# A change to a kernel

A Trainium2 kernel in raw Bass. Each change is traced through the code before it is run; then its result is given, and at the end why.

## The inputs

From the reference program:

~~~python
kernel_name = 'mk_adaln_d2_jaxref_r8_f9ac0c'
~~~

The reference program's inputs, by name, type and shape:

~~~text
L0_attn_J: float32 [4, 1024, 128]
L0_attn_W_Q: float32 [128, 128]
L0_attn_W_K: float32 [128, 128]
L0_attn_gamma: float32 [128]
L0_attn_beta: float32 [128]
L0_ffn_gate_w: float32 [8, 128]
L0_ffn_gate_b: float32 [8]
L0_ffn_w1: float32 [8, 128, 512]
L0_ffn_b1: float32 [8, 512]
L0_ffn_w2: float32 [8, 512, 128]
L0_ffn_b2: float32 [8, 128]
L0_c: float32 [4, 128]
L0_wmod: float32 [128, 768]
L1_attn_W_emb: float32 [2048, 128]
L1_attn_W_anchor: float32 [64, 64]
L1_attn_W_out: float32 [128, 1024]
L1_attn_b_out: float32 [128]
L1_ffn_w1_w: float32 [512, 128]
L1_ffn_w1_s: float32 [512]
L1_ffn_w2_w: float32 [512, 128]
L1_ffn_w2_s: float32 [512]
L1_ffn_h1_w: float32 [512, 512]
L1_ffn_h1_s: float32 [512]
L1_ffn_h2_w: float32 [512, 512]
L1_ffn_h2_s: float32 [512]
L1_ffn_w3_w: float32 [128, 512]
L1_ffn_w3_s: float32 [128]
L1_c: float32 [4, 128]
L1_wmod: float32 [128, 768]
~~~

## The kernel

This version passes the check below. Parts that the changes do not touch are left out, as marked.

~~~python
import itertools
from contextlib import ExitStack
import concourse.bass as bass
from concourse import mybir
ALU = mybir.AluOpType
ACT = mybir.ActivationFunctionType
F32 = mybir.dt.float32
F32R = mybir.dt.float32r
I32 = mybir.dt.int32
U32 = mybir.dt.uint32
X = mybir.AxisListType.X
B, N, D = 4, 1024, 128
T = N // 128
G, GT = 2, 4
GW = GT * 128
E, HC = 8, 4
# ... lines 17 to 22 left out
NT = (B * N * TOP_K + E * (GW - 1)) // GW
DUMMY = E * REGION
NCOL = 9
C1A0, SA0, C1B0, SB0, GA1, GABO, C1B1, SB1, GBS3 = range(NCOL)
NROW = 5
R_GG, R_GBETA, R_GB0, R_C1A1, R_SA1 = range(NROW)
# ... lines 29 to 33 left out
    def __init__(self, sem, jobs, by=1):
        self.sem, self.jobs, self.by = sem, list(jobs), by
        self.at = {job: i for i, job in enumerate(self.jobs)}
# ... lines 37 to 43 left out
    def raise_(self, job):
        assert self.jobs[self.raised % len(self.jobs)] == job, (job, self.jobs[self.raised % len(self.jobs)])
        self.raised += 1
        return self.sem, self.by
class Once:
    def __init__(self, sem, jobs):
        self.sem, self.jobs = sem, list(jobs)
        self.at = {job: i for i, job in enumerate(self.jobs)}
        self.raised = 0
    def done(self, job):
        return self.sem, self.at[job] + 1
    def raise_(self, job):
        assert self.jobs[self.raised] == job, (job, self.jobs[self.raised])
        self.raised += 1
        return self.sem, 1
def build(nc, ins, out):
    ctx = ExitStack()
    with ctx:
        def sb(name, shape, dt=F32):
            return ctx.enter_context(nc.sbuf_tensor(name, shape, dt))
        def sem(name):
            return ctx.enter_context(nc.semaphore(name))
        def f(ap):
            return ap.bitcast(F32)
        xa = sb("xa", [128, B, T, 128])
# ... lines 69 to 74 left out
        onehot = sb("onehot", [32, 1024], F32R)
        rows = sb("rows", [128, B, NROW, 128])
        modt = sb("modt", [128, B, NCOL])
        ident = sb("ident", [128, 128])
        wwt = sb("wwt", [128, 128])
        ltri = sb("ltri", [128, 128], F32R)
        ones_r = sb("ones_r", [128, 128], F32R)
# ... lines 82 to 86 left out
        fs = sb("fs", [128, 4 * HC + 1])
        neghalf = sb("neghalf", [128, T])
        jv = sb("jv", [128, 32])
# ... lines 90 to 102 left out
        pad = sb("pad", [128, 1])
# ... lines 104 to 107 left out
        bout = sb("bout", [128, 1])
        stats = sb("stats", [128, T, 6])
        LNS = ("L0a", "L0i", "L0b", "L1a", "L1b")
        mv = {k: sb(f"mv_{k}", [128, T, 2]) for k in LNS}
        ve = {k: sb(f"ve_{k}", [128, T]) for k in LNS}
        rs = {k: sb(f"rs_{k}", [128, B, T]) for k in LNS}
        nmr = {k: sb(f"nmr_{k}", [128, B, T]) for k in ("L0a", "L0b")}
        silu = sb("silu", [128, 8])
        gs = sb("gs", [128, 128])
        pmean = sb("pmean", [128, 1])
# ... lines 118 to 138 left out
        def at(name, kb, shape, dt=F32):
            return nc.alloc_sbuf_tensor_at(name, shape, dt, offset=arena_at + kb * 1024)
# ... lines 141 to 146 left out
        raw = [at(f"raw{i}", 24 * i, [128, 2, 2, 512]) for i in range(2)]
# ... lines 148 to 152 left out
        oh_f = at("oh_f", 48, [32, 1024])
# ... lines 154 to 159 left out
        pm = at("pm", 76, [128, 2, 128])
        pcat = at("pcat", 77, [128, 2, 128])
        zb = at("zb", 80, [128, 2, T, 128])
        h1T = at("h1T", 88, [128, 2, G, GW])
        h1 = at("h1", 96, [128, 2, T, 128])
        wm = at("wm", 80, [128, 2, 768])
        mod = at("mod", 88, [128, 2, 6, 128])
        all_rows = at("all_rows", 96, [128, NROW, 128])
# ... lines 168 to 173 stand in the diff
        yT = at("yT", 90, [128, 2, GW])
        ended = at("ended", 72, [128, NT, E])
        ended_at = at("ended_at", 79, [128, NT, E])
        mpick = at("mpick", 73, [128, NT, HC, E])
# ... lines 178 to 188 left out
        ps = ctx.enter_context(nc.psum_tensor("ps", [128, 8, 512], F32))
        scratch = nc.dram_tensor("rows_by_batch", (B, NROW * 128), F32, kind="Internal").ap()
# ... lines 191 to 193 left out
        gs2, ts, cs, bs, tiles_ = range(G), range(T), range(HC), range(B), range(NT)
        bgs = [(b, g) for b in bs for g in gs2]
        l_mod, l_mod1, l_ln, l_small, l_rows, l_rows1, l_scr, l_ffn, l_emb, l_dummy, l_pad = (sem(n) for n in
            ("mod_loaded", "mod1_loaded", "gamma_beta_loaded", "small_loaded", "rows_loaded", "rows1_loaded", "rows_written",
             "ffn_loaded", "emb_loaded", "dummy_written", "pads_written"))
        l_x = [sem(f"x_loaded{b}") for b in bs]
        l_w = [sem(f"w_loaded{q}") for q in range(4)]
# ... lines 201 to 208 stand in the diff
        pe_zT, pe_h0 = Once(sem("pe_zT"), bgs), Once(sem("pe_h0"), bgs)
        pe_gram, pe_P = Once(sem("pe_gram"), bs), Once(sem("pe_P"), bs)
# ... lines 211 to 223 stand in the diff
        dve_gt, dve_gap, dve_sel, dve_w = (Once(sem(n), bs) for n in ("dve_gt", "dve_gap", "dve_sel", "dve_w"))
        dve_rank, dve_pos = Once(sem("dve_rank"), bs), Once(sem("dve_pos"), bs)
        dve_tot, dve_meta, dve_ypos = Once(sem("dve_tot"), bs), sem("dve_meta"), sem("dve_ypos")
# ... lines 227 to 230 left out
        mp_x, mp_f, mp_s, mp_y = (Once(sem(n), o) for n, o in
                                  (("mp_x", tiles_), ("mp_f", jcs), ("mp_s", tiles_), ("mp_y", tiles_)))
        ma_hi, ma_gelu, ma_y = (Once(sem(n), o) for n, o in (("ma_hi", tiles_), ("ma_gelu", jcs), ("ma_y", tiles_)))
        md_lo, md_split, md_y = (Once(sem(n), o) for n, o in (("md_lo", tiles_), ("md_split", jcs), ("md_y", tiles_)))
# ... lines 235 to 240 left out
        pe_logits = Events(sem("pe_logits"), ts)
        pe_maxT = Events(sem("pe_maxT"), ts)
        pe_shift = Events(sem("pe_shift"), ts)
        pe_z = Events(sem("pe_z"), ts)
        pe_attnT = Events(sem("pe_attnT"), [(t, h) for t in ts for h in range(2)])
# ... lines 246 to 255 left out
        act_maxT = Events(sem("act_maxT"), ts)
        act_exp = Events(sem("act_exp"), ts)
        act_attnT = Events(sem("act_attnT"), [(t, h) for t in ts for h in range(2)])
# ... lines 259 to 274 left out
        dve_max = Events(sem("dve_max"), ts)
        dve_rec = Events(sem("dve_rec"), ts)
# ... lines 277 to 286 left out
        every = [v for i, v in enumerate(every) if v not in every[:i] and v not in ln_events] + ln_events
# ... lines 288 to 290 left out
                    (1, "h2"): (pe_ffn, (1, "h1", 3))}
        ffn_outs = [j for o in ffn_order for j in ffn_jobs(*o)]
# ... lines 293 to 298 stand in the diff
        L1_PARTS = [(fab, 0, 1024), (fh1, 1024, 2048), (fh2, 3072, 2048), (fy, 5120, 512)]
        def hset(s):
            return hid[:, s] if s < 2 else hidc[:, 0]
        def col(j, b):
            return modt[:, b, j:j + 1]
        def over_tiles(row, b, n):
            return rows[:, b, row, :].unsqueeze(1).broadcast_to([128, n, 128])
# ... lines 306 to 309 left out
        def _(sp):
            def load(dst, src, s):
                sp.dma_start(dst, src).then_inc(s, 16)
            for ev in every:
                sp.sem_inc(ev.sem, ev.credit())
# ... lines 315 to 320 left out
            for dst, src in [(wkq[:, 0, :], ins["W_K"]), (wkq[:, 1, :], ins["W_Q"]), (gatew[:, :], ins["gate_w"]),
                             (bout[:, :], ins["b_out"]), (fs[:, :], ins["scales"]), (b1[:, :], ins["b1"]),
                             (b2[:, :], ins["b2"]), (gateb[:, :], ins["gate_b"].partition_broadcast(128))]:
                load(dst, src, l_small)
            for b in range(1, B):
                load(xa[:, b], by_tile(ins["x"][b]), l_x[b])
            def expert_weights(q):
# ... lines 328 to 339 stand in the diff
            for q in range(4):
                sp.wait_ge(w_lo[q], 2)
                load(wsplit[2 * q:2 * q + 2].rearrange("e p n -> p e n"),
# ... lines 343 to 345 left out
            sp.wait_ge(w_stored[2], 16)
            load(ffn_raw[:, :], ins["ffn"], l_ffn)
            sp.wait_ge(dve_meta, 1)
            sp.nop(nofuse=True)
            row = sp.alloc_register("row")
# ... lines 351 to 354 left out
            def weights(j):
                sp.reg_load(which, expert[0:1, j:j + 1])
                load(f(wbuf[:, j % 3]).rearrange("p w s n -> p (w s n)"),
                     wsplit[bass.ds(sp.snap(which), 1)].rearrange("o p n -> p (o n)"), m_w[j % 3])
# ... lines 359 to 361 left out
            def store_y(j):
                sp.wait_ge(*md_y.done(j))
                load(ydisp[j * GW:(j + 1) * GW, :].rearrange("(p i) d -> p i d", i=GT), ysb[:, j % 2], y_stored[j % 2])
            for q in range(4):
                sp.wait_ge(w_stored[q], 16)
            sp.wait_ge(dve_ypos, 1)
            for j in range(3):
                weights(j)
            sp.wait_ge(l_dummy, 16)
            sp.wait_ge(l_pad, E * 16)
            for b in bs:
                sp.wait_ge(scattered[b], TOP_K * T * 16)
# ... lines 374 to 378 left out
            for j in tiles_:
                if j >= 2:
                    store_y(j - 2)
                if j + 3 < NT:
                    sp.wait_ge(*mp_x.done(j))
                    tile_rows(j + 3)
                    sp.wait_ge(*mp_s.done(j))
# ... lines 386 to 388 left out
            for b in bs:
                for g in gs2:
                    sp.wait_ge(*dve_res.now(("F", g), b))
                    load(by_tile(out[b])[:, g * GT:(g + 1) * GT, :], xb[:, b % 2, g * GT:(g + 1) * GT, :],
                         out_stored[b % 2][g])
            for i in range(2):
                for g in gs2:
                    sp.wait_ge(out_stored[i][g], 16 * B // 2)
        @block.gpsimd
        def _(pool):
            gp = nc.gpsimd
            gp.memset(ident[:, :], 0.0).then_inc(u_pool, 1)
            gp.memset(ones[:, :], 1.0).then_inc(u_pool, 1)
            gp.memset(ones_f[:, :], 1.0).then_inc(u_pool, 1)
            gp.memset(neghalf[:, :], -0.5).then_inc(u_pool, 1)
            gp.memset(oh_f[:, :], 0.0).then_inc(u_pool, 1)
# ... lines 405 to 414 left out
            gp.memset(zeros[:, :, :], 0.0).then_inc(u_pool, 1)
            def rstd(k, b):
                pool.wait_ge(*dve_var[k].done(b))
                gp.tensor_tensor(rs[k][:, b, :], ve[k][:, :], neghalf[:, :], ALU.pow)\
                    .then_inc(*pool_rs[k].raise_(b))
            def scatter(b, part):
                pool.wait_ge(*act_h1.done((b, 1)))
                pool.wait_ge(*dve_pos.done(b))
                for t in part:
# ... lines 424 to 436 stand in the diff
                    if b and (t, k) == (g * GT, 0):
                        pool.wait_ge(*dve_comb.now(g, b - 1))
                    gp.indirect_dma_start(yb[:, k, t, :], None, ydisp,
# ... lines 440 to 445 left out
            def modulate(g, b):
                pool.wait_ge(*norm["L1a"].now(g, b))
                h = hn[:, g * GT:(g + 1) * GT, :]
                gp.tensor_tensor(h, h, over_tiles(R_C1A1, b, GT), ALU.mult).then_inc(*pool_mul.raise_(g))
                pool.wait_ge(*pool_mul.now(g, b))
                gp.tensor_tensor(h, h, over_tiles(R_SA1, b, GT), ALU.add).then_inc(*pool_h.raise_(g))
# ... lines 452 to 459 left out
            for b in bs:
                more = b + 1 < B
# ... lines 462 to 469 left out
                for t in range(1, T):
# ... lines 471 to 475 left out
                    gp.tensor_tensor(asum, asum, ring[:, 2 * (t % 2):2 * (t % 2) + 2, :]
                                     .rearrange("p a n -> p (a n)"), ALU.add).then_inc(*pool_asum.raise_(t))
# ... lines 478 to 486 left out
                if more:
                    pool.wait_ge(*dve_split.now((1, "ab", HC - 1), b))
# ... lines 489 to 491 left out
        def _(act):
            sc = nc.scalar
            def copy(dst, src, scale=1.0):
                return sc.activation(dst, src, ACT.Copy, scale=scale)
# ... lines 496 to 499 left out
            def from_psum(bank, dst, ev, job, func=ACT.Copy, **kw):
                sc.activation(dst, ps[:, bank, :], func, **kw).then_inc(*ev.raise_(job))
            def expert_hi(q):
                act.wait_ge(l_w[q], 32)
                if q >= 2:
                    act.wait_ge(w_stored[q - 2], 16)
                copy(parts[q % 2][:, :, :, :, :].rearrange("p e w s n -> p w e s n")[:, :, :, 0, :], raw[q % 2][:, :, :, :])\
# ... lines 507 to 513 stand in the diff
                        last.then_inc(*ev.raise_((b, t // GT)))
            def z_made(b):
                if b >= 2:
                    act.wait_ge(*pe_zT.done((b - 2, 1)))
                normalize("L0a", xa[:, b], z[:, b % 2], b, act_z)
# ... lines 519 to 522 left out
            def h0T_out(b, g):
                act.wait_ge(*pe_zT.done((b, g)))
                if b >= 2:
                    act.wait_ge(*pe_jn.done((b - 2, 1)))
                from_psum(z_bank(b, g), h0T[:, b % 2, g, :], act_h0T, (b, g), ACT.Identity, scale=col(C1A0, b), bias=col(SA0, b))
            def h0_out(b, g):
                act.wait_ge(*pe_h0.done((b, g)))
                if b:
                    act.wait_ge(*pe_gram.done(b - 1))
                from_psum(z_bank(b, g), h0[:, g * GT:(g + 1) * GT, :].rearrange("p t d -> p (t d)"), act_h0, (b, g))
            def gram_out(b):
                act.wait_ge(*pe_gram.done(b))
                if b:
                    act.wait_ge(*pe_P.done(b - 1))
                copy(gs[:, :], ps[:, 1, 0:128]).then_inc(*act_gs.raise_(b))
            def h1T_out(b, g):
                act.wait_ge(*pe_zbT.done((b, g)))
                if b >= 2:
                    act.wait_ge(*pe_gate.done(b - 2))
                    act.wait_ge(*pe_h1.done((b - 2, 1)))
                from_psum(7, h1T[:, b % 2, g, :], act_h1T, (b, g), ACT.Identity, scale=col(C1B0, b), bias=col(SB0, b))
            def h1_out(b, g):
                act.wait_ge(*pe_h1.done((b, g)))
                if b >= 2:
                    act.wait_ge(scattered[b - 2], TOP_K * T * 16)
                from_psum(7, h1[:, b % 2, g * GT:(g + 1) * GT, :].rearrange("p t d -> p (t d)"), act_h1, (b, g))
            def tanh(b):
                act.wait_ge(*dve_gap.done(b))
# ... lines 551 to 556 stand in the diff
            load_table(ACT.Tanh)
            def first_half(b):
                for g in gs2:
# ... lines 560 to 593 stand in the diff
            def x_hi(j):
                act.wait_ge(*mp_x.done(j))
                if j >= 2:
                    act.wait_ge(*mp_f.done((j - 2, HC - 1)))
# ... lines 598 to 643 left out
            def hidden(g, part, b, midway=None):
                dst = hset(sets[g, part])
# ... lines 646 to 699 left out
            for b in bs:
                more = b + 1 < B
# ... lines 702 to 757 left out
        def _(dve):
            v = nc.vector
            flat = "p a n -> p (a n)"
            first, second = [sem("dve_chain_a"), 0], [sem("dve_chain_b"), 0]
            chains = {"setup": first, "rows": first, "experts": first, **{b: second for b in bs}}
            def settle(own, ins_):
                chain = chains[own]
                chain[1] += 1
                ins_.then_inc(chain[0], 1)
                dve.wait_ge(chain[0], chain[1])
# ... lines 768 to 779 left out
            def split(own, dst_hi, dst_lo, src, ev, job):
                settle(own, v.tensor_copy(dst_hi, src))
                v.tensor_tensor(dst_lo, src, f(dst_hi), ALU.subtract).then_inc(*ev.raise_(job))
# ... lines 783 to 786 left out
            def over_j(ap, n=E):
                return ap.unsqueeze(1).broadcast_to([128, NT, n])
            def inverse_root(k, b):
                own, y, v_ = "rows", rs[k][:, b, :], ve[k][:, :]
                dve.wait_ge(*dve_var[k].done(b))
                settle(own, v.tensor_scalar(y.bitcast(I32), v_.bitcast(I32), -0.5, ROOT_BITS, ALU.mult, ALU.add))
                for _ in range(3):
# ... lines 794 to 802 stand in the diff
            def minus_mean(k, b):
                if b < POOL_ROOTS[k]:
                    dve.wait_ge(*pool_rs[k].done(b))
                v.scalar_tensor_tensor(nmr[k][:, b, :], mv[k][:, :, 0], -1.0, rs[k][:, b, :], ALU.mult, ALU.mult)\
                    .then_inc(*dve_nmr[k].raise_(b))
            def centred(b):
                own = "rows"
                dve.wait_ge(*pe_P.done(b))
                if b >= 2:
                    dve.wait_ge(*pe_jn.done((b - 2, 1)))
                v.scalar_tensor_tensor(pm[:, b % 2, :], ps[:, 1, 128:256], D ** -0.5, ident[:, :], ALU.mult, ALU.add)\
                    .then_inc(*dve_pm.raise_(b))
# ... lines 815 to 823 stand in the diff
            def inner_stats(b):
                for g in gs2:
# ... lines 826 to 832 stand in the diff
                        last = v.scalar_tensor_tensor(xa[:, b, t, :], jn(t, 4), rs["L0i"][:, b, t:t + 1], xa[:, b, t, :],
                                                      ALU.mult, ALU.add)
                    last.then_inc(*dve_x1.raise_((b, g)))
                dve.wait_ge(*dve_x1.done((b, 1)))
            def second_stats(b):
                v.memset(pad[:, :], 0.0)
                norm_stats("rows", "L0b", 0, [xa[:, b, t, :] for t in ts]).then_inc(*dve_var["L0b"].raise_(b))
            def choose(b):
                own = "rows"
                dve.wait_ge(*pe_gate.done(b))
                v.tensor_tensor(gt[:, :, :], ps[:, 6, GATES].rearrange("p (t e) -> p t e", t=T), over_t(gateb[:, :]),
                                ALU.add).then_inc(*dve_gt.raise_(b))
                dve.wait_ge(*dve_gt.done(b))
                settle(own, v.tensor_reduce(best[:, 0, :], gt[:, :, :], X, ALU.max))
                for k, src in enumerate((gt, g2)):
# ... lines 848 to 851 left out
                    if k == 0:
# ... lines 853 to 856 left out
                        v.tensor_tensor(gap[:, :], best[:, 0, :], best[:, 2, :], ALU.subtract).then_inc(*dve_gap.raise_(b))
                v.tensor_tensor(sel[:, :, :], chosen[:, b, 0], chosen[:, b, 1], ALU.add).then_inc(*dve_sel.raise_(b))
                dve.wait_ge(*dve_sel.done(b))
            def totals(b):
                settle("rows", v.tensor_reduce(tsum[:, :], f(sel[:, :, :]).rearrange("p t e -> p e t"), X, ALU.add))
                dve.wait_ge(*pe_rank.done(b))
                v.tensor_tensor(tot[:, :], f(tot[:, :]), tsum[:, :], ALU.add).then_inc(*dve_tot.raise_(b))
            def weights(b):
                dve.wait_ge(*act_th.done(b))
                v.tensor_scalar(wgt[:, b, 0, :], th[:, :], 0.5, 0.5, ALU.mult, ALU.add)
                v.tensor_scalar(wgt[:, b, 1, :], th[:, :], -0.5, 0.5, ALU.mult, ALU.add).then_inc(*dve_w.raise_(b))
            def positions(b):
                own = "rows"
                dve.wait_ge(*pe_rank.done(b))
                v.tensor_tensor(rank[:, :, :], ps[:, 6, RANKS].rearrange("p (t e) -> p t e", t=T), over_t(erow[:, :]),
                                ALU.add).then_inc(*dve_rank.raise_(b))
                dve.wait_ge(*dve_rank.done(b))
                settle(own, v.tensor_tensor(place[:, :, :, :], chosen[:, b],
                                            rank[:, :, :].unsqueeze(1).broadcast_to([128, TOP_K, T, E]), ALU.mult))
                settle(own, v.tensor_reduce(posf[:, b], place[:, :, :, :], X, ALU.add))
                v.tensor_copy(pos[:, b], posf[:, b]).then_inc(*dve_pos.raise_(b))
            def plan_tiles():
# ... lines 879 to 909 left out
                v.tensor_reduce(b2sel[:, :], ended_at[:, :, :], X, ALU.add).then_inc(dve_meta, 1)
            def y_positions():
# ... lines 912 to 918 left out
                settle(own, v.tensor_tensor(movedf[:, :], movedf[:, :], posf[:, :, :, :].rearrange("p b k t -> p (b k t)"),
                                            ALU.add))
                v.tensor_copy(ypos[:, :, :, :].rearrange("p b k t -> p (b k t)"), movedf[:, :]).then_inc(dve_ypos, 1)
            def remainders(q, i):
                dve.wait_ge(*w_hi.done(q))
# ... lines 924 to 969 stand in the diff
            v.tensor_scalar(tot[:, :], jv[:, 0:E], 0.0, None, ALU.mult)
# ... lines 971 to 1014 stand in the diff
                w, at_, n = L1_PARTS[i]
                dve.wait_ge(*f_hi.done(i))
                v.tensor_tensor(w[:, 1, :], ffn_raw[:, at_:at_ + n], f(w[:, 0, :]), ALU.subtract).then_inc(f_lo, 1)
# ... lines 1018 to 1021 left out
            def split_expert(j, c):
# ... lines 1023 to 1026 left out
                if c in ACT_HI:
                    v.tensor_tensor(lo, ring[:, c, :], f(hi), ALU.subtract).then_inc(*md_split.raise_((j, c)))
# ... lines 1029 to 1062 left out
            def normalized(k, g, b):
                dve.wait_ge(*root[k].now(g, b))
                for i in range(GT):
                    t = g * GT + i
                    dst = hn[:, t, :] if k == "L1a" else misc[:, g, i * 128:(i + 1) * 128]
# ... lines 1068 to 1112 left out
            def hidden(g, part, b, midway=None):
                if (g, part) in set_free:
                    ev, job = set_free[g, part]
                    dve.wait_ge(*ev.now(job, b))
                dst = hset(sets[g, part])
# ... lines 1118 to 1154 left out
            settle("rows", v.tensor_reduce(flag[:, :], ps[0:1, 0, 0:128], X, ALU.max))
            settle("rows", v.tensor_scalar(flag[:, :], flag[:, :], 0.0, None, ALU.is_gt))
# ... lines 1157 to 1165 left out
            for b in bs:
                more = b + 1 < B
# ... lines 1168 to 1225 left out
        def _(pe):
            te = nc.tensor
# ... lines 1228 to 1231 left out
            def three(out_, w, x, first, last_, all_=True):
                te.matmul(out_, w(0), x(0), start=first, stop=False)
                if not all_:
                    return te.matmul(out_, w(0), x(1), start=False, stop=last_)
                te.matmul(out_, w(0), x(1), start=False, stop=False)
                return te.matmul(out_, w(1), x(0), start=False, stop=last_)
            def tiles(x, g):
                return [x[:, t, :] for t in range(g * GT, (g + 1) * GT)]
# ... lines 1240 to 1246 stand in the diff
                    pe.wait_ge(*act_h0.done((b - 1, g if b < 2 else 1)))
                transposes(z_bank(b, g), tiles(z[:, b % 2], g)).then_inc(*pe_zT.raise_((b, g)))
            def h0_back(b, g):
                pe.wait_ge(*act_h0T.done((b, g if b < 2 else 1)))
                if g and b >= 2:
                    pe.wait_ge(*act_h0.done((b, 0)))
                transposes(z_bank(b, g), quarters(h0T[:, b % 2, g, :])).then_inc(*pe_h0.raise_((b, g)))
            def gram(b):
                if b:
                    pe.wait_ge(*dve_pm.done(b - 1))
                for g in gs2:
                    pe.wait_ge(*act_h0.done((b, g)))
                    for t in range(g * GT, (g + 1) * GT):
                        last = te.matmul(ps[:, 1, 0:128], h0[:, t, :], h0[:, t, :], start=t == 0, stop=t == T - 1)
                last.then_inc(*pe_gram.raise_(b))
            def product(b):
                pe.wait_ge(*act_gs.done(b))
                te.matmul(ps[:, 1, 128:256], wwt[:, :], gs[:, :], start=True, stop=True).then_inc(*pe_P.raise_(b))
            def first_half(b):
                for g in gs2:
                    z_transposed(b, g)
                for g in gs2:
                    h0_back(b, g)
                gram(b)
                product(b)
# ... lines 1272 to 1276 left out
            def jn_raw(b):
                pe.wait_ge(*dve_pm.done(b))
                if b:
                    pe.wait_ge(*dve_var["L0i"].done(b - 1))
                for g in gs2:
                    rows_times(b, 2, pm[:, b % 2, :], g, pe_raw)
            def jn_centred(b):
                pe.wait_ge(*dve_pcat.done(b))
                for g in gs2:
                    if b:
# ... lines 1287 to 1293 stand in the diff
                    pe.wait_ge(*act_h0.done((1, 1)))
                transposes(7, tiles(zb[:, b % 2], g)).then_inc(*pe_zbT.raise_((b, g)))
            def h1_back(b, g):
# ... lines 1297 to 1307 left out
            def ranks(b):
# ... lines 1309 to 1311 left out
                r_ = ps[:, 6, RANKS]
                last = te.matmul(r_, ltri[:, :], sel[:, :, :].rearrange("p t e -> p (t e)"), start=True, stop=False)
                for t in range(T - 1):
                    n = T - 1 - t
                    last = te.matmul(r_[:, (t + 1) * E:], ones_r[:, :],
                                     sel[:, t, :].unsqueeze(1).broadcast_to([128, n, E]),
                                     start=False, stop=False, skip_group_check=True)
                last = te.matmul(r_, ones_r[:, :], tot[:, :].unsqueeze(1).broadcast_to([128, T, E]),
# ... lines 1320 to 1364 stand in the diff
            pe.wait_ge(*dve_tot.done(B - 1))
            pe.wait_ge(*dve_rank.done(B - 1))
            te.matmul(ps[:, 6, COUNTS], ones_r[:, :], tot[:, :], start=True, stop=True).then_inc(pe_cnt, 1)
# ... lines 1368 to 1472 left out
            def first_layer(g, b, all_):
                pe.wait_ge(*dve_hT.now(("ffn", g), b))
                for c in cs:
                    for k in "ab":
                        pe.wait_ge(*bank_read((g, k, c), b))
                        at_ = ("ab".index(k) * HC + c) * 128
                        three(ps[:, ffn_bank(g, k, c), :], lambda i: fab[:, i, at_:at_ + 128], lambda i: hT[:, i, g, :],
                              True, True, all_).then_inc(*pe_ffn.raise_((g, k, c)))
            def hidden_layer(g, part, w, src, b, all_, midway=None):
                x = hset(sets[g, src])
                for pair in range(2):
                    if pair and midway:
                        midway()
                    for kc in cs:
                        pe.wait_ge(*dve_split.now((g, src, kc), b))
                        for o in (2 * pair, 2 * pair + 1):
                            if kc == 0:
                                pe.wait_ge(*bank_read((g, part, o), b))
                            at_ = kc * 512 + o * 128
# ... lines 1492 to 1544 left out
            def second_layer(all_):
# ... lines 1546 to 1551 left out
                for b in bs:
                    more = b + 1 < B
# ... lines 1554 to 1636 left out
~~~

## The check

Each version is built for the chip and then run in the instruction-level simulator with its race detector on. The run must end, and the outputs must be finite and agree with the reference within bounds. A version can fail by a data race, a semaphore race, a deadlock, NaN or inf, wrong values, a read of memory that it has not written, or a refusal by the build. The simulator fills memory that was never written with NaN and refuses most reads of bytes that still belong to an earlier tile. The race detector takes semaphore waits and drains, with what follows from them, as order. Queue order serves between TensorE's matmuls and transposes, except in the row-tile case below; on another engine it does not order a compute instruction's write after an earlier compute instruction's read, whatever the distance. It also counts as data races, when nothing orders them, two engines on one PSUM bank and 32-partition quadrant, reads included; two matmuls from different row tiles of one tiling mode into one bank and quadrant; and two Pool instructions in which different Q7 cores both read or both write the same 16 partitions, the cores being counted from each operand's start partition. A wait on an engine's compute instruction covers its earlier compute instructions. Most reads of SBUF or PSUM bytes last written under another tensor's name are refused, padding included.

## Change 1, to the kernel above

~~~diff
--- before.py
+++ after.py
@@ -168,6 +168,7 @@
         work = at("work", 99, [128, 4, 128])
         gb_rows = at("gb_rows", 101, [128, 2, 128])
         wkq = at("wkq", 102, [128, 2, 128])
+        first_rows = at("first_rows", 103, [128, 2, 128])
         wbuf = at("wbuf", 56, [128, 3, 2, 2, 512], F32R)
         xs = at("xs", 80, [128, 3, GT, 128])
         ysb = at("ysb", 86, [128, 2, GT, 128])
@@ -201,8 +202,9 @@
         w_stored = [sem(f"w_stored{q}") for q in range(4)]
         scattered = [sem(f"scattered{b}") for b in bs]
         u_pool, u_silu = sem("consts_made"), sem("silu_made")
-        pe_setup = Once(sem("pe_setup"), ["raw0", "raw1", "ww", "cols", "iota"])
-        dve_setup = Once(sem("dve_setup"), ["mod", "rows", "modt", "wwt", "consts", "jv"])
+        pe_setup = Once(sem("pe_setup"), ["cols0", "raw0", "raw1", "ww", "rows", "cols"])
+        dve_setup = Once(sem("dve_setup"), ["modt0", "wwt", "consts", "rows", "modt", "jv"])
+        act_raw, pool_rows, pool_mod = Once(sem("act_raw"), range(2)), Once(sem("pool_rows"), range(2)), sem("pool_mod")
         w_hi, w_lo = Once(sem("w_hi"), range(4)), [sem(f"w_lo{q}") for q in range(4)]
         f_hi, f_lo = Once(sem("f_hi"), range(4)), sem("f_lo")
         u_emb, u_anch, u_anch_hi, u_vout = (sem(n) for n in ("emb_made", "anch_made", "anch_hi", "vout_made"))
@@ -211,13 +213,14 @@
         pe_raw, pe_jn = Once(sem("pe_raw"), bgs), Once(sem("pe_jn"), bgs)
         pe_zbT, pe_h1 = Once(sem("pe_zbT"), bgs), Once(sem("pe_h1"), bgs)
         pe_gate, pe_rank, pe_cnt = Once(sem("pe_gate"), bs), Once(sem("pe_rank"), bs), sem("pe_cnt")
-        act_z, act_zb = Once(sem("act_z"), bgs), Once(sem("act_zb"), bgs)
+        act_z, act_zb = Once(sem("act_z"), bgs[1:]), Once(sem("act_zb"), bgs[1:])
+        dve_z = Once(sem("dve_z"), ["z", "zb"])
         act_h0T, act_h0 = Once(sem("act_h0T"), bgs), Once(sem("act_h0"), bgs)
         act_h1T, act_h1 = Once(sem("act_h1T"), bgs), Once(sem("act_h1"), bgs)
         act_gs, act_th = Once(sem("act_gs"), bs), Once(sem("act_th"), bs)
         dve_var = {k: Once(sem(f"dve_var_{k}"), bs) for k in ("L0a", "L0i", "L0b")}
         dve_nmr = {k: Once(sem(f"dve_nmr_{k}"), bs) for k in ("L0a", "L0b")}
-        POOL_ROOTS = {"L0a": B, "L0i": B, "L0b": 1}
+        POOL_ROOTS = {"L0a": 3, "L0i": 2, "L0b": 1}
         pool_rs = {k: Once(sem(f"pool_rs_{k}"), range(n)) for k, n in POOL_ROOTS.items()}
         dve_pm, dve_pcat = Once(sem("dve_pm"), bs), Once(sem("dve_pcat"), bs)
         dve_x1 = Once(sem("dve_x1"), bgs)
@@ -293,6 +296,10 @@
         FFN_BANKS = 6
         def ffn_bank(*job):
             return 2 + (ffn_outs.index(job) + 1) % FFN_BANKS
+        def z_done(b, g):
+            return act_z.done((b, g)) if b or g else dve_z.done("z")
+        def zb_done(b, g):
+            return act_zb.done((b, g)) if b or g else dve_z.done("zb")
         def z_bank(b, g):
             return 7 if g and b < 2 else 0
         GATES, RANKS, COUNTS = slice(0, T * E), slice(T * E, 2 * T * E), slice(2 * T * E, 2 * T * E + E)
@@ -328,12 +335,13 @@
                 for i, w in enumerate(("w1", "w2")):
                     load(raw[q % 2][:, i].rearrange("p e n -> p (e n)"), ins[w][:, q * 1024:(q + 1) * 1024], l_w[q])
             expert_weights(0)
-            sp.wait_ge(*dve_setup.done("rows"))
-            load(scratch.rearrange("b (r d) -> b r d", r=NROW), all_rows[0:B], l_scr)
-            sp.wait_ge(l_scr, 16)
-            for first, s in ((True, l_rows), (False, l_rows1)):
-                r = slice(0, R_GB0) if first else slice(R_GB0, NROW)
-                load(rows[:, :, r, :], scratch.rearrange("b (r d) -> b r d", r=NROW)[:, r, :].partition_broadcast(128), s)
+            for i, s in enumerate((l_rows, l_rows1)):
+                r = (slice(0, R_GB0), slice(R_GB0, NROW))[i]
+                there = scratch.rearrange("b (r d) -> b r d", r=NROW)[:, r, :]
+                sp.wait_ge(*pool_rows.done(i))
+                load(there, all_rows[0:B, r], l_scr)
+                sp.wait_ge(l_scr, 16 * (i + 1))
+                load(rows[:, :, r, :], there.partition_broadcast(128), s)
             expert_weights(1)
             sp.wait_ge(u_pool, 10)
             load(disp[DUMMY:DUMMY + GW, :].rearrange("(p i) d -> p i d", i=GT), zeros[:, :, :], l_dummy)
@@ -424,13 +432,37 @@
                     for k in range(TOP_K):
                         gp.indirect_dma_start(disp, bass.IndirectOffsetOnAxis(pos[:, b, k, t:t + 1].bitcast(U32), 0),
                                               h1[:, b % 2, t, :], None).then_inc(scattered[b], 16)
-            for k, b in (("L0a", 0), ("L0a", 1), ("L0a", 2), ("L0i", 0), ("L0a", 3), ("L0b", 0), ("L0i", 1)):
+            done = [0]
+            def settled(ins_):
+                done[0] += 1
+                ins_.then_inc(pool_mod, 1)
+                pool.wait_ge(pool_mod, done[0])
+            def modulation(l):
+                pool.wait_ge(*act_raw.done(l))
+                mj = mod[0:B, l].rearrange("p (a j) d -> p j a d", a=2)
+                w_ = work[0:B]
+                settled(gp.tensor_scalar(mj[:, 1], mj[:, 1], 1.0, None, ALU.add))
+                settled(gp.tensor_scalar(w_[:, 0:2, :], mj[:, 2], 0.0, 2.0, ALU.is_ge, ALU.mult))
+                settled(gp.tensor_scalar(w_[:, 0:2, :], w_[:, 0:2, :], -1.0, None, ALU.add))
+                settled(gp.tensor_tensor(w_[:, 2:4, :], w_[:, 0:2, :], mj[:, 2], ALU.mult))
+                settled(gp.tensor_scalar(w_[:, 2:4, :], w_[:, 2:4, :], 0.25, None, ALU.max))
+                settled(gp.tensor_tensor(mj[:, 2], w_[:, 0:2, :], w_[:, 2:4, :], ALU.mult))
+            r_ = all_rows[0:B]
+            rstd("L0a", 0)
+            modulation(0)
+            pool.wait_ge(l_ln, 32)
+            settled(gp.tensor_tensor(r_[:, R_GG, :], mod[0:B, 0, 2, :], gb_rows[0:B, 0, :], ALU.mult))
+            gp.tensor_tensor(r_[:, R_GBETA, :], mod[0:B, 0, 2, :], gb_rows[0:B, 1, :], ALU.mult)\
+                .then_inc(*pool_rows.raise_(0))
+            rstd("L0a", 1)
+            modulation(1)
+            settled(gp.tensor_copy(r_[:, R_GB0, :], mod[0:B, 0, 5, :]))
+            settled(gp.tensor_copy(r_[:, R_C1A1, :], mod[0:B, 1, 1, :]))
+            gp.tensor_copy(r_[:, R_SA1, :], mod[0:B, 1, 0, :]).then_inc(*pool_rows.raise_(1))
+            for k, b in (("L0i", 0), ("L0b", 0), ("L0i", 1), ("L0a", 2)):
                 rstd(k, b)
             for b in bs:
-                scatter(b, range(0, 4))
-                if b + 2 < B:
-                    rstd("L0i", b + 2)
-                scatter(b, range(4, T))
+                scatter(b, ts)
             def gather(b, places):
                 for t, k in places:
                     g = t // GT
@@ -507,7 +539,7 @@
                     .then_inc(*w_hi.raise_(q))
             def normalize(k, src, dst, b, ev):
                 act.wait_ge(*dve_nmr[k].done(b))
-                for t in ts:
+                for t in ts if b else range(GT, T):
                     last = sc.activation(dst[:, t, :], src[:, t, :], ACT.Identity, scale=rs[k][:, b, t:t + 1],
                                          bias=nmr[k][:, b, t:t + 1])
                     if t % GT == GT - 1:
@@ -551,6 +583,11 @@
                 if b:
                     act.wait_ge(*dve_w.done(b - 1))
                 sc.activation(th[:, :], gap[:, :], ACT.Tanh, scale=0.5).then_inc(*act_th.raise_(b))
+            def raw_out(l):
+                act.wait_ge(*pe_setup.done(f"raw{l}"))
+                for j in range(2):
+                    last = copy(mod[0:B, l, 3 * j:3 * j + 3, :].rearrange("p j d -> p (j d)"), ps[0:B, 2 + 2 * l + j, 0:384])
+                last.then_inc(*act_raw.raise_(l))
             act.wait_ge(l_mod, 32)
             sc.activation(silu[:, :], silu[:, :], ACT.Silu).then_inc(u_silu, 1)
             act.wait_ge(u_pool, 5)
@@ -560,34 +597,28 @@
                     h0T_out(b, g)
                 for g in gs2:
                     h0_out(b, g)
+                gram_out(b)
+            raw_out(0)
             z_made(0)
+            raw_out(1)
+            act.wait_ge(*dve_setup.done("modt0"))
+            first_half(0)
+            z_made(1)
+            first_half(1)
             act.wait_ge(*dve_setup.done("modt"))
-            first_half(0)
-            gram_out(0)
-            z_made(1)
-            z_made(2)
-            first_half(1)
-            gram_out(1)
             for b in bs:
-                more = b + 2 < B
                 zb_made(b)
                 for g in gs2:
                     h1T_out(b, g)
-                    if more:
-                        h0T_out(b + 2, g)
-                if b + 1 < B:
-                    expert_hi((0, 1, 3)[b])
+                if b + 2 < B:
+                    z_made(b + 2)
                 for g in gs2:
                     h1_out(b, g)
-                    if more:
-                        h0_out(b + 2, g)
-                if more:
-                    gram_out(b + 2)
-                if b == 0:
-                    z_made(3)
                 tanh(b)
-                if b == 1:
-                    expert_hi(2)
+                if b + 2 < B:
+                    first_half(b + 2)
+                for q in ((0,), (1,), (2, 3), ())[b]:
+                    expert_hi(q)
             act.wait_ge(l_ffn, 16)
             for i, (w, at_, n) in enumerate(L1_PARTS):
                 copy(w[:, 0, :], ffn_raw[:, at_:at_ + n]).then_inc(*f_hi.raise_(i))
@@ -794,9 +825,23 @@
                     settle(own, v.tensor_tensor(newton[:, 0, :], y, v_, ALU.mult))
                     settle(own, v.scalar_tensor_tensor(newton[:, 1, :], newton[:, 0, :], -0.5, y, ALU.mult, ALU.mult))
                     settle(own, v.scalar_tensor_tensor(y, newton[:, 1, :], 1.5, y, ALU.add, ALU.mult))
+            def norm_ready(k, b):
+                if b >= POOL_ROOTS[k]:
+                    inverse_root(k, b)
+                minus_mean(k, b)
+            def half_normalized(k, dst, job):
+                for t in range(GT):
+                    last = v.tensor_scalar(dst[:, 0, t, :], xa[:, 0, t, :], mv[k][:, t, 0:1], rs[k][:, 0, t:t + 1],
+                                           ALU.subtract, ALU.mult)
+                last.then_inc(*dve_z.raise_(job))
             def beta(b):
                 dve.wait_ge(*act_z.done((b, 1)))
-                settle("rows", v.tensor_tensor(xa[:, b], xa[:, b], over_tiles(R_GBETA, b, T), ALU.add))
+                if b == 0:
+                    dve.wait_ge(*dve_z.done("z"))
+                row = over_tiles(R_GBETA, b, T) if b else first_rows[:, 1, :].unsqueeze(1).broadcast_to([128, T, 128])
+                if b == 1:
+                    dve.wait_ge(l_rows, 16)
+                settle("rows", v.tensor_tensor(xa[:, b], xa[:, b], row, ALU.add))
             def first_stats(b):
                 dve.wait_ge(l_x[b], 16)
                 norm_stats("rows", "L0a", 0, [xa[:, b, t, :] for t in ts]).then_inc(*dve_var["L0a"].raise_(b))
@@ -815,9 +860,8 @@
                 dve.wait_ge(*dve_pm.done(b))
                 settle(own, v.tensor_reduce(pmean[:, :], pm[:, b % 2, :], X, ALU.add))
                 settle(own, v.tensor_scalar(pmean[:, :], pmean[:, :], -1.0 / D, None, ALU.mult))
-                if b == 0:
-                    dve.wait_ge(l_rows, 16)
-                v.scalar_tensor_tensor(pcat[:, b % 2, :], pm[:, b % 2, :], pmean[:, :], rows[:, b, R_GG, :], ALU.add, ALU.mult)\
+                v.scalar_tensor_tensor(pcat[:, b % 2, :], pm[:, b % 2, :], pmean[:, :],
+                                       rows[:, b, R_GG, :] if b else first_rows[:, 0, :], ALU.add, ALU.mult)\
                     .then_inc(*dve_pcat.raise_(b))
             def jn(t, bank):
                 return ps[:, bank + t // GT, (t % GT) * 128:(t % GT + 1) * 128]
@@ -826,7 +870,8 @@
                     dve.wait_ge(*pe_raw.done((b, g)))
                 norm_stats("rows", "L0i", 0, [jn(t, 2) for t in ts]).then_inc(*dve_var["L0i"].raise_(b))
             def residual_1(b):
-                dve.wait_ge(*pool_rs["L0i"].done(b))
+                if b < POOL_ROOTS["L0i"]:
+                    dve.wait_ge(*pool_rs["L0i"].done(b))
                 for g in gs2:
                     dve.wait_ge(*pe_jn.done((b, g)))
                     for t in range(g * GT, (g + 1) * GT):
@@ -924,46 +969,36 @@
                 v.tensor_tensor(parts[q % 2][:, :, i, 1, :], raw[q % 2][:, i], f(parts[q % 2][:, :, i, 0, :]),
                                 ALU.subtract).then_inc(w_lo[q], 1)
             first_stats(0)
-            minus_mean("L0a", 0)
-            def modulation(l):
-                m = mod[0:B, l]
-                for j in range(2):
-                    last = v.tensor_copy(m[:, 3 * j:3 * j + 3, :].rearrange("p j d -> p (j d)"), ps[0:B, 2 * l + j, 0:384])
-                settle("setup", last)
-                mj = m.rearrange("p (a j) d -> p j a d", a=2)
-                w_ = work[0:B]
-                v.tensor_scalar(mj[:, 1], mj[:, 1], 1.0, None, ALU.add)
-                v.tensor_scalar(w_[:, 0:2, :], mj[:, 2], 0.0, 2.0, ALU.is_ge, ALU.mult)
-                settle("setup", v.scalar_tensor_tensor(w_[:, 2:4, :], mj[:, 2], -1.0, mj[:, 2], ALU.mult, ALU.max))
-                settle("setup", v.tensor_scalar(w_[:, 2:4, :], w_[:, 2:4, :], 0.25, None, ALU.max))
-                settle("setup", v.scalar_tensor_tensor(mj[:, 2], w_[:, 0:2, :], -1.0, w_[:, 2:4, :], ALU.add, ALU.mult))
-            dve.wait_ge(*pe_setup.done("raw0"))
-            modulation(0)
-            dve.wait_ge(*pe_setup.done("raw1"))
-            modulation(1)
-            dve.wait_ge(l_ln, 32)
-            v.memset(pad[:, :], 0.0).then_inc(*dve_setup.raise_("mod"))
-            r_ = all_rows[0:B]
-            v.tensor_tensor(r_[:, R_GG, :], mod[0:B, 0, 2, :], gb_rows[0:B, 0, :], ALU.mult)
-            v.tensor_tensor(r_[:, R_GBETA, :], mod[0:B, 0, 2, :], gb_rows[0:B, 1, :], ALU.mult)
-            v.tensor_copy(r_[:, R_GB0, :], mod[0:B, 0, 5, :])
-            v.tensor_copy(r_[:, R_C1A1, :], mod[0:B, 1, 1, :])
-            v.tensor_copy(r_[:, R_SA1, :], mod[0:B, 1, 0, :]).then_inc(*dve_setup.raise_("rows"))
-            dve.wait_ge(l_small, 8 * 16)
-            dve.wait_ge(*pe_setup.done("cols"))
-            pt = ps[:, 1, 0:8 * B].rearrange("p (j b) -> p b j", b=B)
-            v.tensor_copy(modt[:, :, C1A0:GA1 + 1], pt[:, :, 0:5])
-            v.tensor_scalar(modt[:, :, GABO], pt[:, :, 4], bout[:, :], None, ALU.mult)
-            v.tensor_copy(modt[:, :, C1B1:SB1 + 1], pt[:, :, 5:7])
-            v.tensor_scalar(modt[:, :, GBS3], pt[:, :, 7], fs[:, 4 * HC:4 * HC + 1], None, ALU.mult).then_inc(*dve_setup.raise_("modt"))
+            dve.wait_ge(*pe_setup.done("cols0"))
+            pt = ps[:, 1, 0:2 * B].rearrange("p (j b) -> p b j", b=B)
+            v.tensor_scalar(modt[:, :, C1A0], pt[:, :, 0], 1.0, None, ALU.add)
+            v.tensor_copy(modt[:, :, SA0], pt[:, :, 1]).then_inc(*dve_setup.raise_("modt0"))
+            norm_ready("L0a", 0)
+            half_normalized("L0a", z, "z")
             dve.wait_ge(*pe_setup.done("ww"))
-            v.tensor_copy(wwt[:, :], ps[:, 4, 0:128]).then_inc(*dve_setup.raise_("wwt"))
+            v.tensor_copy(wwt[:, :], ps[:, 6, 0:128]).then_inc(*dve_setup.raise_("wwt"))
             dve.wait_ge(u_pool, 9)
             v.tensor_copy(ltri[:, :], tri_f[:, :])
             v.tensor_copy(ones_r[:, :], ones_f[:, :]).then_inc(*dve_setup.raise_("consts"))
-            v.tensor_copy(onehot[:, :], oh_f[:, :])
-            dve.wait_ge(*pe_setup.done("iota"))
-            settle("setup", v.tensor_copy(jv[:, :], ps[:, 5, 0:32]))
+            first_stats(1)
+            dve.wait_ge(*pe_setup.done("rows"))
+            v.tensor_copy(first_rows[:, :, :].rearrange("p r d -> p (r d)"), ps[:, 6, 0:256])\
+                .then_inc(*dve_setup.raise_("rows"))
+            dve.wait_ge(*dve_setup.done("rows"))
+            centred(0)
+            norm_ready("L0a", 1)
+            beta(0)
+            inner_stats(0)
+            dve.wait_ge(l_small, 8 * 16)
+            dve.wait_ge(*pe_setup.done("cols"))
+            pt = ps[:, 6, 0:6 * B].rearrange("p (j b) -> p b j", b=B)
+            v.tensor_copy(modt[:, :, C1B0:GA1 + 1], pt[:, :, 0:3])
+            v.tensor_scalar(modt[:, :, GABO], pt[:, :, 2], bout[:, :], None, ALU.mult)
+            v.tensor_copy(modt[:, :, C1B1:SB1 + 1], pt[:, :, 3:5])
+            v.tensor_scalar(modt[:, :, GBS3], pt[:, :, 5], fs[:, 4 * HC:4 * HC + 1], None, ALU.mult).then_inc(*dve_setup.raise_("modt"))
+            settle("setup", v.tensor_copy(jv[:, :], ps[:, 6, 128:160]))
+            residual_1(0)
+            second_stats(0)
             v.tensor_scalar(order[:, :], jv[:, 0:E], -1.0, float(E), ALU.mult, ALU.add)
             v.tensor_scalar(erow[:, :], jv[:, 0:E], float(REGION), None, ALU.mult)
             v.tensor_scalar(thr[:, :], jv[:, 0:E], float(GW), None, ALU.mult)
@@ -971,44 +1006,38 @@
             v.tensor_tensor(upto[:, :, :], jv[:, 0:E].unsqueeze(1).broadcast_to([128, E, E]),
                             jv[:, 0:E].unsqueeze(2).broadcast_to([128, E, E]), ALU.is_le).then_inc(*dve_setup.raise_("jv"))
             dve.wait_ge(*dve_setup.done("jv"))
+            norm_ready("L0b", 0)
+            half_normalized("L0b", zb, "zb")
+            centred(1)
+            beta(1)
+            inner_stats(1)
+            v.tensor_copy(onehot[:, :], oh_f[:, :])
+            first_stats(2)
             def both(q):
                 for i in range(2):
                     remainders(q, i)
-            first_stats(1)
-            minus_mean("L0a", 1)
-            centred(0)
-            first_stats(2)
-            beta(0)
-            inner_stats(0)
-            minus_mean("L0a", 2)
-            first_stats(3)
-            residual_1(0)
-            second_stats(0)
-            minus_mean("L0a", 3)
-            centred(1)
-            minus_mean("L0b", 0)
-            beta(1)
-            inner_stats(1)
             for b in bs:
+                choose(b)
+                if b == 0:
+                    norm_ready("L0a", 2)
                 if b + 1 < B:
                     residual_1(b + 1)
-                choose(b)
+                positions(b)
                 if b + 1 < B:
                     second_stats(b + 1)
-                    inverse_root("L0b", b + 1)
-                    minus_mean("L0b", b + 1)
-                positions(b)
+                    norm_ready("L0b", b + 1)
+                totals(b)
+                weights(b)
+                if b == 0:
+                    first_stats(3)
+                    norm_ready("L0a", 3)
+                for q in ((0,), (1,), (2, 3), ())[b]:
+                    both(q)
                 if b + 2 < B:
                     centred(b + 2)
-                if b + 1 < B:
-                    both((0, 1, 3)[b])
-                if b + 2 < B:
                     beta(b + 2)
                     inner_stats(b + 2)
-                totals(b)
-                weights(b)
-                if b == 1:
-                    both(2)
+                    inverse_root("L0i", b + 2)
             plan_tiles()
             y_positions()
             for i in range(4):
@@ -1240,7 +1269,7 @@
             def quarters(x):
                 return [x[:, t * 128:(t + 1) * 128] for t in range(GT)]
             def z_transposed(b, g):
-                pe.wait_ge(*act_z.done((b, g)))
+                pe.wait_ge(*z_done(b, g))
                 if g and b >= 2:
                     pe.wait_ge(*act_h0T.done((b, 0)))
                 elif b:
@@ -1287,7 +1316,7 @@
                         pe.wait_ge(*dve_x1.done((b - 1, g)))
                     rows_times(b, 4, pcat[:, b % 2, :], g, pe_jn)
             def zb_transposed(b, g):
-                pe.wait_ge(*act_zb.done((b, g)))
+                pe.wait_ge(*zb_done(b, g))
                 if g or b:
                     pe.wait_ge(*(act_h1T.done((b, 0)) if g else act_h1.done((b - 1, 1))))
                 else:
@@ -1320,45 +1349,61 @@
                                  start=False, stop=True)
                 last.then_inc(*pe_rank.raise_(b))
             pe.wait_ge(u_silu, 1)
+            for j, at_ in enumerate((1, 0)):
+                last = te.matmul(ps[:, 1, j * B:(j + 1) * B], wm[:, 0, at_ * 128:(at_ + 1) * 128], silu[:, 0:4],
+                                 start=True, stop=True)
+            last.then_inc(*pe_setup.raise_("cols0"))
             for l in range(2):
                 if l:
                     pe.wait_ge(l_mod1, 16)
                 for j in range(2):
-                    last = te.matmul(ps[0:B, 2 * l + j, 0:384], silu[:, 4 * l:4 * l + 4],
+                    last = te.matmul(ps[0:B, 2 + 2 * l + j, 0:384], silu[:, 4 * l:4 * l + 4],
                                      wm[:, l, 384 * j:384 * (j + 1)], start=True, stop=True)
                 last.then_inc(*pe_setup.raise_(f"raw{l}"))
             pe.wait_ge(l_small, 8 * 16)
-            te.matmul(ps[:, 4, 0:128], wkq[:, 0, :], wkq[:, 1, :], start=True, stop=True).then_inc(*pe_setup.raise_("ww"))
+            te.matmul(ps[:, 6, 0:128], wkq[:, 0, :], wkq[:, 1, :], start=True, stop=True).then_inc(*pe_setup.raise_("ww"))
             pe.wait_ge(u_pool, 7)
-            pe.wait_ge(*dve_setup.done("mod"))
-            for j, (l, at_) in enumerate([(0, 1), (0, 0), (0, 4), (0, 3), (1, 2), (1, 4), (1, 3), (1, 5)]):
-                last = te.transpose(ps[:, 1, j * B:(j + 1) * B], mod[0:B, l, at_, :], ident[0:B, 0:B])
-            last.then_inc(*pe_setup.raise_("cols"))
-            pe.wait_ge(*dve_setup.done("consts"))
-            te.matmul(ps[:, 5, 0:128], ones_r[:, :], ltri[:, :], start=True, stop=True).then_inc(*pe_setup.raise_("iota"))
+            for g in gs2:
+                z_transposed(0, g)
+            for g in gs2:
+                h0_back(0, g)
+            pe.wait_ge(*pool_rows.done(0))
             pe.wait_ge(*dve_setup.done("wwt"))
-            pe.wait_ge(*dve_setup.done("modt"))
-            first_half(0)
+            te.matmul(ps[:, 6, 0:256], ident[0:B, 0:1].broadcast_to([B, 128]),
+                      all_rows[0:B, 0:2, :].rearrange("p r d -> p (r d)"), start=True, stop=True)\
+                .then_inc(*pe_setup.raise_("rows"))
+            gram(0)
+            product(0)
             jn_raw(0)
             jn_centred(0)
-            first_half(1)
+            for g in gs2:
+                z_transposed(1, g)
+            pe.wait_ge(*pool_rows.done(1))
+            pe.wait_ge(*dve_setup.done("rows"))
+            for j, (l, at_) in enumerate([(0, 4), (0, 3), (1, 2), (1, 4), (1, 3), (1, 5)]):
+                te.transpose(ps[:, 6, j * B:(j + 1) * B], mod[0:B, l, at_, :], ident[0:B, 0:B])
+            pe.wait_ge(*dve_setup.done("consts"))
+            te.matmul(ps[:, 6, 128:256], ones_r[:, :], ltri[:, :], start=True, stop=True).then_inc(*pe_setup.raise_("cols"))
+            for g in gs2:
+                h0_back(1, g)
+            gram(1)
+            product(1)
             jn_raw(1)
             jn_centred(1)
             pe.wait_ge(*dve_setup.done("jv"))
             for b in bs:
                 for g in gs2:
                     zb_transposed(b, g)
-                    if b + 2 < B:
-                        z_transposed(b + 2, g)
                 gates(b)
                 for g in gs2:
                     h1_back(b, g)
-                    if b + 2 < B:
-                        h0_back(b + 2, g)
-                if b + 2 < B:
-                    gram(b + 2)
                 ranks(b)
                 if b + 2 < B:
+                    for g in gs2:
+                        z_transposed(b + 2, g)
+                    for g in gs2:
+                        h0_back(b + 2, g)
+                    gram(b + 2)
                     product(b + 2)
                     jn_raw(b + 2)
                     jn_centred(b + 2)
~~~

### Trace

1. Inventory, in diff order.
- `first_rows` is added at arena 103 KiB, 1 KiB.
- `pe_setup` and `dve_setup` get new job orders; `act_raw`, `pool_rows`, `pool_mod` and `dve_z` are new.
- `act_z`/`act_zb` drop job (0,0). `POOL_ROOTS` becomes 3, 2, 1. `z_done`/`zb_done` are new.
- SP splits the store of `all_rows` to `scratch` in two, each half followed by its load into `rows`, on `pool_rows`, `l_scr`, `l_rows`, `l_rows1`.
- Pool takes over the modulation (`mod`, `work`, `all_rows`) and keeps four later roots. Scatter is unsplit.
- ACT: `normalize` skips half of b=0, `raw_out` reads banks 2 to 5, and the main order changes.
- DVE: `norm_ready` and `half_normalized` are new; `beta`, `centred` and `residual_1` change waits or sources; setup and loop are reordered.
- PE: `cols0` goes in bank 1, raw in banks 2 to 5, and ww, rows, cols and iota in bank 6; setup and loop are reordered.

2. Arena. `wkq` ends at 103 KiB and `first_rows` takes 103 to 104. `h1` covers 96 to 104, so slot 1 (100 to 104) overlaps it. Does `h1_out(1)` overwrite live rows? `first_rows` is read in `centred(0)` and `beta(0)`, both before DVE raises `modt`, and ACT waits `dve_setup.done("modt")` before its loop. That overlap is ordered.

3. Setup PSUM. Bank 1: `cols0` is read by DVE before `modt0`. `gram(0)` waits `act_h0`, and ACT waits `modt0` before `first_half(0)`. Bank 6: ww is copied before `wwt`, which PE awaits before the rows matmul. The rows result is copied before `dve_setup.done("rows")`, which PE awaits before the transposes. Banks 2 to 5: ACT reads them in `raw_out`, ahead of `gram_out(0)` on its queue, and `jn_raw(0)` waits `dve_pm`, which follows `pe_P` and `act_gs`. A wait on an ACT instruction covers the earlier ones, so these four banks are ordered too.

4. New operands. Pool's ops touch only SBUF (`mod`, `work`, `gb_rows`, `all_rows`), and `settled` waits each one out. The rows matmul uses `ident[0:B, 0:1].broadcast_to([B, 128])`: column 0 is 1,0,0,0, which picks batch 0's rows for all 128 outputs. That is the right value for `first_rows`. `modt` columns C1A0 and SA0 come from wm column blocks 1 and 0, with 1.0 added to block 1, as Pool does to `mj[:, 1]`.

5. Could the new order deadlock? Pool: rstd(L0a,0) needs `first_stats(0)`. Then `modulation(0)` needs `act_raw(0)`, whose ACT step comes first and needs only PE raw0. PE z_transposed(0,0) needs `dve_z` "z", and h0_back needs ACT after `modt0`. DVE waits "rows" from PE, which needs `pool_rows` 1 and `wwt`, both raised earlier. `z_transposed(1, g)` needs `z_made(1)`, which needs `norm_ready("L0a", 1)`, after `centred(0)`. `cols` needs `pool_rows` 2, and Pool awaits only rstd(L0a,1) and `act_raw(1)`. In the loop, b=0: `choose(0)` needs gates(0), then `norm_ready("L0a", 2)` uses a root Pool made before any scatter. ACT's z_made(2) follows h1T_out(0). `both(0)` needs `expert_hi(0)` after `first_half(2)`, served by PE after ranks(0). No cycle appears in the printed lines.

6. Who orders reads of `rows`? SP's load `load(rows[:, :, r, :], there.partition_broadcast(128), s)` for i=0 writes R_GG and R_GBETA of every batch and raises `l_rows` by 16. The old `centred` had `if b == 0: dve.wait_ge(l_rows, 16)`, which covered every later batch. That line is gone. The only printed DVE wait in its place is in `beta`: `if b == 1: dve.wait_ge(l_rows, 16)`.

7. DVE order in setup is `centred(0)`, `norm_ready("L0a", 1)`, `beta(0)`, `inner_stats(0)`, ..., `norm_ready("L0b", 0)`, `half_normalized`, `centred(1)`, `beta(1)`. For b=0 both readers use `first_rows`, so no wait is needed. For b=1, `centred(1)` reads `rows[:, b, R_GG, :] if b else ...`, that is `rows[:, 1, 0, :]`, and it is issued before `beta(1)`'s wait.

8. Does some other chain carry `l_rows` into `centred(1)`? Its waits are `pe_P.done(1)` and `dve_pm.done(1)`. `pe_P(1)` follows gram(1), `act_gs(1)`, `act_h0(1)`, `pool_rows` 2, and the `dve_setup` jobs up to "rows". Pool raises `pool_rows` before the DMA is issued and never waits `l_rows`. ACT's waits up to `first_half(1)` are `l_mod`, `u_pool`, raw, nmr, `modt0` and PE events. SP waits `l_scr` but does not wait `l_rows` before its next printed loads. DVE's other waits (among them `l_small`, `u_pool`, `l_x`) are different semaphores. None contains the completion of this load. The Trainium skill's DMA page says data has landed only once the full semaphore increment has arrived, so the DMA write and DVE's read are unordered.

9. A second place: the second store reads `all_rows[0:B, R_GB0:]` (97 to 98.5 KiB). `h1_out(0, g)` on ACT writes `h1[:, 0]` at 96 to 100 KiB after `pe_h1(0, g)`. Only SP waits `l_scr` for 32, and the printed predecessors of `h1_out(0)` reach Pool's `pool_rows` but neither `l_scr` 32 nor `l_rows1`. PE's `h1_back` body is partly left out, so this is a likely further race, later than the one in step 8.

10. Would the first show as NaN instead? Load i=0 starts soon after `pool_rows` 1, while `centred(1)` comes after gram, jn and the statistics of batch 0. The bytes have probably landed by then, and the values would be right. The race detector still sees a DMA write and a DVE read with no wait between them, on every schedule. If the load were late, an unwritten read would appear instead.

11. Weighing: the layout, banks, operands and progress hold. The wait on `l_rows` moved one call too late, so `centred(1)` reads R_GG unordered with its load. The `all_rows` reuse ranks second. The forecast is a data race reported on `rows`.

Verdict before the run: it fails with a data race (chance of passing: 4 in 100).

### Result

The version failed with a data race.

~~~text
RaceCondition: Single-core race (core 0)
READ(rows) without proper synchronization with prior op WRITE(rows) that updates rows_loaded to 16, but this READ only waited on rows_loaded >= 0. The prior op is SDMA packets on HWDGE queue of SP (qSPDynamicHW) engines 0,1,2,3,4,5,6,7,8,9,10,11,12,13,14,15 (#20 on engine 0).
Prior Instruction I-165 :  SP DMACopy wait:S[rows_written]>=16 out=[dt.float32@rows_set:[[2560, 128], [640, 4], [1, 256]]] in=[dt.float32@rows_by_batch_set:[[0, 128], [640, 4], [1, 256]]] queue=qSPDynamicHW mode=Copy oob_is_err=True cce_op=AluOpType.bypass single_packet=False ant_dge_precooked=True  update:S[rows_loaded]+=16
Current Instruction I-3140 : DVE TensorScalarPtr wait:S[dve_chain_a]>=14 out=[dt.float32@pcat_71_set+128:[[256, 128], [1, 128]]] in=[dt.float32@pm_70_set+128:[[256, 128], [1, 128]], dt.float32@pmean_set:[[1, 128], [1, 1]], dt.float32@rows_set+640:[[2560, 128], [1, 128]]] op0=AluOpType.add reverse0=False op1=AluOpType.mult reverse1=False apply_transpose=False is_tensor_scalar_addr=False is_scalar_tensor_tensor=True is_tensor_tensor_scan=False negate_second_output=False  update:S[dve_pcat]++1
~~~

## Trying a fix

Step 8 found it: DVE I-3140 is `centred(1)` reading `rows` at 640, and SP I-165 raises `rows_loaded` to 16, uncounted. The wait must precede that read and then still covers `beta`. Step 9's `all_rows` reuse, likely unordered, needs `l_scr` at 32 before `h1_out(0, 0)`.

~~~diff
--- before.py
+++ after.py
@@ -578,4 +578,6 @@
                 if b >= 2:
                     act.wait_ge(scattered[b - 2], TOP_K * T * 16)
+                if b == 0:
+                    act.wait_ge(l_scr, 32)
                 from_psum(7, h1[:, b % 2, g * GT:(g + 1) * GT, :].rearrange("p t d -> p (t d)"), act_h1, (b, g))
             def tanh(b):
@@ -840,6 +842,4 @@
                     dve.wait_ge(*dve_z.done("z"))
                 row = over_tiles(R_GBETA, b, T) if b else first_rows[:, 1, :].unsqueeze(1).broadcast_to([128, T, 128])
-                if b == 1:
-                    dve.wait_ge(l_rows, 16)
                 settle("rows", v.tensor_tensor(xa[:, b], xa[:, b], row, ALU.add))
             def first_stats(b):
@@ -861,4 +861,6 @@
                 settle(own, v.tensor_reduce(pmean[:, :], pm[:, b % 2, :], X, ALU.add))
                 settle(own, v.tensor_scalar(pmean[:, :], pmean[:, :], -1.0 / D, None, ALU.mult))
+                if b == 1:
+                    dve.wait_ge(l_rows, 16)
                 v.scalar_tensor_tensor(pcat[:, b % 2, :], pm[:, b % 2, :], pmean[:, :],
                                        rows[:, b, R_GG, :] if b else first_rows[:, 0, :], ALU.add, ALU.mult)\
~~~

`centred(1)` now waits for the full load, and `beta(1)` and later batches follow on DVE. Both `l_scr` stores finish before `h1_out(0, 0)` overwrites `all_rows`; their 32 counts need only Pool's two `pool_rows` jobs, so no cycle arises. The remaining risk is a further race in arena reuse whose lines are left out or in reordered work, such as the later `onehot` copy. The patched places look closed, so a pass is more likely than not. Chance of passing: 77 in 100.

The patched version passed the check.

The run confirms that the patched version passes the check; it was not run on a chip. The patch cures the reported race and keeps the new order; the wait in `centred(1)` also covers `beta(1)`. The `h1_out` hunk was not tested alone and rests partly on the left-out body of `h1_back`, so its need is not proven. The two `pool_rows` jobs that its wait needs rest in turn on `act_raw`, `l_ln` and `dve_var["L0a"]`.

## Why change 1 failed

The deciding rule comes from the Trainium skill's DMA page: the full semaphore increment means that the data has landed. `pool_rows` shows that `all_rows` is ready, not that the later load into `rows` has landed. Before the change, the wait in `centred(0)` preceded every read of `rows` by `centred` and `beta`.

On a chip. A chip has no such order either, so it could read stale bytes, however likely it is that the load has finished by then; that was not run.

The trace in hindsight. The forecast was right, and by the real cause. Steps 6, 7 and 8 decided it and hold. One clause in step 4 is too wide: `settled` does not wait out every Pool op, because the `R_GBETA` product and the `R_SA1` copy raise `pool_rows` instead. This does no harm, since the printed readers of those rows wait for `pool_rows`.

Step 9 holds on the printed waits, but it rested partly on the left-out body of `h1_back`, and the message does not name this pair, so the race is likely. The patched version closes that place with `act.wait_ge(l_scr, 32)` in `h1_out`; its pass does not show that the race was there. Step 10's late-load case was not run. The stop at the first race does not settle step 5's finding of no cycle; the patched version, which keeps this order apart from the added waits, supports it.

To carry over. When a change gives batch 0 its own copy of DMA-loaded data and moves the load's wait to batch 1, list every reader of the loaded buffer in queue order and check that, on each engine that reads it, the first read is ordered after the load's completion, by its own wait or by one that follows from it. Where one store is split in two, check also that whatever reuses the source bytes is ordered after the completion of each store that reads them.
